# A change to a kernel

A Trainium2 kernel in raw Bass. Each change is traced through the code before it is run; then its result is given, and at the end why.

## The inputs

From the reference program:

~~~python
kernel_name = 'mk_early_fusion_d1_tok_img4096_r4_9c5c8c'
~~~

The reference program's inputs, by name, type and shape:

~~~text
x: float32 [16, 128, 64, 2]
txt: float32 [16, 77, 1024]
L0_tok_log_dt: float32 [128]
L0_tok_B: float32 [128, 64, 2]
L0_tok_inv_A_real: float32 [128, 64]
L0_tok_A_imag: float32 [128, 64]
L0_attn_Wqkv: float32 [1024, 1088]
L0_attn_Wo: float32 [1024, 1024]
L0_ffn_base_W: float32 [1024, 1024]
L0_ffn_base_b: float32 [1024]
L0_ffn_router_W: float32 [15, 1024]
L0_ffn_router_b: float32 [15]
L0_ffn_A: float32 [8, 16, 1024]
L0_ffn_B: float32 [8, 1024, 16]
L0_ffn_expert_map: int32 [15]
~~~

## The kernel

This version passes the check below. Parts that the changes do not touch are left out, as marked.

~~~python
import math
from contextlib import ExitStack
import numpy as np
import concourse.bass as bass
from concourse import mybir
F32, F32R, I32 = mybir.dt.float32, mybir.dt.float32r, mybir.dt.int32
ALU, ACT, AX = mybir.AluOpType, mybir.ActivationFunctionType, mybir.AxisListType
SEQS, CH, STATES = 16, 128, 64
TXT, DM = 77, 1024
S = CH + TXT
TOK = SEQS * S
HEADS, HD = 32, 32
KC = DM // 128
EXPERTS, RANK, ROUTES = 8, 16, 15
ER = EXPERTS * RANK
EPS = 1e-5
AH = DM // 128
ROUND = 1.5 * 2.0 ** 23
TWO_PI = 6.28318
HCH = 16
MIX_STEPS = CH // HCH
# ... lines 22 to 24 left out
SLOTS = 9
BANKS = 3
GH = 8
# ... lines 28 to 36 left out
NEWTON = 3
# ... lines 38 to 41 left out
def wait_apart(eng, sem, count, met, met_count=1):
# ... lines 43 to 48 left out
class Chain:
    def __init__(self, eng, sem, base=0, met=None):
        self.eng, self.sem, self.base, self.n, self.met = eng, sem, base, 0, met
    def issued(self, ins):
        self.n += 1
        ins.then_inc(self.sem, 1)
    def wait(self, apart=False):
        if apart:
            wait_apart(self.eng, self.sem, self.base + self.n, self.met)
        else:
            self.eng.wait_ge(self.sem, self.base + self.n)
    def done(self, ins, apart=False):
        self.n += 1
        ins.then_inc(self.sem, 1)
        if apart:
            wait_apart(self.eng, self.sem, self.base + self.n, self.met)
        else:
            self.eng.wait_ge(self.sem, self.base + self.n)
RSQRT_LINKS = 1 + 3 * NEWTON
def rsqrt_step(nc, k, y, v, t):
    if k == 0:
        return nc.vector.tensor_scalar(y.bitcast(I32), v.bitcast(I32), -0.5, RSQRT_GUESS, ALU.mult, ALU.add)
    if k % 3 == 1:
        return nc.vector.tensor_tensor(t, y, y, ALU.mult)
    if k % 3 == 2:
        return nc.vector.scalar_tensor_tensor(out=t, in0=t, scalar=-0.5, in1=v, op0=ALU.mult, op1=ALU.mult)
    return nc.vector.scalar_tensor_tensor(out=y, in0=t, scalar=1.5, in1=y, op0=ALU.add, op1=ALU.mult)
# ... lines 76 to 82 left out
    link(v.scalar_tensor_tensor(out=r, in0=n, scalar=-0.693359375, in1=x, op0=ALU.mult, op1=ALU.add))
    link(v.scalar_tensor_tensor(out=r, in0=n, scalar=0.693359375 - math.log(2.0), in1=r, op0=ALU.mult, op1=ALU.add))
    link(v.tensor_scalar(y, r, 1.0 / 5040, None, ALU.mult))
    for k in (6, 5, 4, 3, 2, 1):
        link(v.scalar_tensor_tensor(out=y, in0=y, scalar=1.0 / math.factorial(k), in1=r, op0=ALU.add, op1=ALU.mult))
    link(v.tensor_scalar(n.bitcast(I32), n, 2.0 ** 23, 127 * 2.0 ** 23, ALU.mult, ALU.add))
    link(v.scalar_tensor_tensor(out=y, in0=y, scalar=1.0, in1=n, op0=ALU.add, op1=ALU.mult))
def mixer_block(nc, ctx, io, W):
    def sb(name, shape, dt=F32):
        return ctx.enter_context(nc.sbuf_tensor(name, shape, dt))
    def sem(name):
        return ctx.enter_context(nc.semaphore(name))
    xre, xim = sb("xre", [128, CH, SEQS]), sb("xim", [128, CH, SEQS])
    par = sb("par", [128, 5, CH])
    bvals, avals, phase = sb("bvals", [128, 128]), sb("avals", [128, AH]), sb("phase", [128, 6])
    small = sb("small", [128, 6, CH])
    tab = sb("tab", [128, 4, CH, AH])
    turn_b, mag_b = (W["ht"][:, 2 * i:2 * i + 2, :].rearrange("p s d -> p (s d)").rearrange("p (h b) -> p h b", h=HCH) for i in range(2))
# ... lines 101 to 112 stand in the diff
    ph_ready, sin_ready, tab_ready = sem("ph_ready"), sem("sin_ready"), sem("tab_ready")
# ... lines 114 to 120 stand in the diff
    TH, F_D, SIN1, SIN2, T0, T1, T2, T3, INV, T4 = (early[:, i] for i in range(10))
    DT_ARE, PAIR0, PAIR1 = small[:, 0:2], early[:, 4:6], early[:, 6:8]
    G1, G2 = tab[:, 0], tab[:, 3]
    PIECES = KC + 1
    h_rows = io["h_dram"].rearrange("(c s) (a b) -> a c s b", s=S, b=128)
    def piece(dst, k):
        return dst[:, k * DM:(k + 1) * DM]
# ... lines 128 to 133 stand in the diff
            halves = (slice(0, 64), slice(64, 128))
            sp.dma_start(par[:], io["par"]).then_inc(par_loaded, 16)
            for dst, name in ((bvals, "bvals"), (avals, "avals"), (phase, "phase")):
                sp.dma_start(dst[:], io[name]).then_inc(steps_loaded, 16)
            for dst, name in ((xre, "x_re"), (xim, "x_im")):
# ... lines 139 to 172 stand in the diff
            sp.wait_ge(w2_copied, 32)
            sp.wait_ge(ident_loaded, 16)
        @block.scalar
        def _(act):
# ... lines 177 to 182 left out
            for i in (1, 2):
                act.wait_ge(ph_ready, 1 + i)
                nc.scalar.activation(tab[:, i], tab[:, i], ACT.Sin, scale=-TWO_PI, bias=phase[:, 2 * i + 1:2 * i + 2]).then_inc(sin_ready, 1)
# ... lines 186 to 189 left out
            def magnitudes(step):
                if step == 0:
# ... lines 192 to 230 stand in the diff
            link, free = one.done, one.issued
            v = nc.vector
# ... lines 233 to 240 left out
            v.scalar_tensor_tensor(out=F_D, in0=F_D, scalar=ROUND, in1=TURNS, op0=ALU.subtract, op1=ALU.subtract).then_inc(ph_ready, 1)
            dve.wait_ge(steps_loaded, 16 * STEPS_LOADS)
            tb, ab = TURNS.unsqueeze(2).to_broadcast((128, CH, AH)), avals[:].unsqueeze(1).to_broadcast((128, CH, AH))
            link(v.tensor_tensor(tab[:, 0], tb, ab, ALU.mult))
            for i in (1, 2):
                link(v.tensor_scalar(tab[:, i], tab[:, 0], phase[:, 2 * i:2 * i + 1], ROUND, ALU.add, ALU.add))
                v.scalar_tensor_tensor(out=tab[:, i], in0=tab[:, i], scalar=ROUND, in1=tab[:, 0], op0=ALU.subtract, op1=ALU.subtract).then_inc(ph_ready, 1)
            dve.wait_ge(re_ready, 1)
# ... lines 249 to 255 stand in the diff
                    dve.wait_ge(frac_ready, step)
                link(v.tensor_tensor(turn_b[:], TURNS[:, hs].unsqueeze(2).to_broadcast((128, HCH, 128)),
                                     bvals[:].unsqueeze(1).to_broadcast((128, HCH, 128)), ALU.mult))
# ... lines 259 to 262 left out
                v.scalar_tensor_tensor(out=q, in0=q, scalar=ROUND, in1=turn_b[:], op0=ALU.subtract, op1=ALU.subtract).then_inc(frac_ready, 1)
# ... lines 264 to 293 left out
            def tables(part, link, free):
# ... lines 295 to 305 left out
                v.scalar_tensor_tensor(out=G2[:, hs], in0=td, scalar=-1.0, in1=te, op0=ALU.mult, op1=ALU.subtract).then_inc(tab_ready, 1)
            dve.wait_ge(sin_ready, 5)
            tables(0, link, free)
            for step in range(MIX_STEPS):
# ... lines 310 to 314 left out
                dve.wait_ge(tab_ready, 1 if step < MIX_STEPS // 2 else 2)
                if step == 0:
                    one.wait()
                    dve.wait_ge(x_loaded, 16 * X_LOADS)
                v.tensor_tensor(X[:, step % 2], xre[:, hs].unsqueeze(2).to_broadcast((128, HCH, AH, SEQS)),
# ... lines 320 to 349 stand in the diff
                    if j % 4 == 3:
                        last.then_inc(mix_done, 1)
def attention_block(nc, ctx, io, W):
    def sb(name, shape, dt=F32):
        return ctx.enter_context(nc.sbuf_tensor(name, shape, dt))
    def pb(name, shape):
        return ctx.enter_context(nc.psum_tensor(name, shape, F32))
    def sem(name):
        return ctx.enter_context(nc.semaphore(name))
# ... lines 359 to 361 left out
    ht = W["ht"]
# ... lines 363 to 373 left out
    P = sb("P", [128, 2, GH, CH + S])
# ... lines 375 to 382 left out
    const_loaded, const_ready = sem("att_const_loaded"), sem("att_const_ready")
    h_loaded = W["h_loaded"]
    chain = sem("att_dve_chain")
    xn_ready = sem("xn_ready")
# ... lines 387 to 398 left out
    ta_hi, ta_lo, half_done, half_read, res_stored = sem("ta_hi"), sem("ta_lo"), sem("half_done"), sem("half_read"), sem("res_stored")
# ... lines 400 to 402 left out
    MAIN = [("q", 0), ("q", 1), ("q", 2), "kv", ("q", 3), ("q", 4), ("q", 5), ("q", 6), ("q", 7)]
    Q_SLOT = [MAIN.index(("q", k)) for k in range(KC)]
    KV_SLOT = MAIN.index("kv")
    MAIN_BANK = [0, 1, 0, 1, 0, 1, 0, 1, 2]
    VT_BANK = 2
    V_SLOT = 6
    LN_SLOT = SLOTS - 1
    LN_AT, LN_BANK, FIRST_BANK = [0, 1, 3, 4, 6, 8, 10, 12], [0, 1, 0, 1, 1, 1, 1, 1], [i % BANKS for i in range(KC)]
    def ln_chunk(slot, i, after):
        at = (slot - LN_SLOT) % SLOTS * GH + i - after
        return LN_AT.index(at) if at in LN_AT else None
# ... lines 414 to 422 left out
    def att_unit(slot, lag):
        for back in range(2):
            if slot + back * SLOTS - lag in SCORE_SLOT:
                return back, SCORE_SLOT.index(slot + back * SLOTS - lag)
# ... lines 427 to 439 stand in the diff
        at = GH * slot + i - OUT_FROM - after
        return (at // KC, at % KC) if 0 <= at < HALVES * KC else (None, None)
    def part_of(w, n):
        if MAIN[n] == "kv":
            return w[:, KC * DM:(KC + 1) * DM].rearrange("p (k m) -> p k m", k=KC)
# ... lines 445 to 448 left out
    def half_of(x, half):
        return x[:, half * KC // 2:(half + 1) * KC // 2, :]
# ... lines 451 to 457 left out
        for slot in range(SLOTS):
# ... lines 459 to 467 left out
    with nc.Block() as block:
        @block.sync
        def _(sp):
            def load_h(p, s):
                c, t0, n = TILES[s]
                r0 = p * PT + (c * S + t0)
                sp.dma_start(ht[0:n, s, :], io["h_dram"][bass.ds(r0, n), :]).then_inc(h_loaded[s], 16)
            def stack_q(p, k):
                g, r = k // 2, k % 2
                wait_apart(sp, main_read, SLOTS * p + Q_SLOT[k] + 1, const_loaded, 32)
                wait_count(sp, scores_done, 64 * p + 16 * g - 16)
                for row, src in ((0, q_hi), (HD, q_hi), (2 * HD, q_lo)):
                    sp.dma_start(Qs[row:row + HD, g % 2, 4 * r:4 * r + 4, :].bitcast(F32),
                                 src[:, r, :].bitcast(F32)).then_inc(q_stacked[r], 16)
# ... lines 482 to 486 left out
            def load_wo(n):
                if n >= WO_RING:
                    sp.wait_ge(wo_lo, 2 * (n - WO_RING + 1))
                if MAIN[n] == "kv":
                    src = io["BT"].rearrange("p (k m) -> p k m", k=KC)
                else:
                    j = MAIN[n][1]
                    src = io["Wo"][j]
                sp.dma_start(wo_stage(n), src).then_inc(wo_loaded[n], 16)
            def load_at(t, par, done):
                sp.dma_start(W["at"][:, par], io["att_dram"].rearrange("(k p) t -> p k t", p=128)[:, :, t * 128:(t + 1) * 128]).then_inc(done, 16)
            def load_res(t):
                sp.dma_start(ht[:, RES_SLOT[t], :], io["h_dram"][t * 128:(t + 1) * 128, :]).then_inc(res_loaded[t], 16)
            def store_res(t):
                sp.wait_ge(half_read, 2 * t + 2)
                sp.dma_start(io["h_dram"][t * 128:(t + 1) * 128, :], ht[:, RES_SLOT[t], :]).then_inc(res_stored, 16)
            def body(p, first, last):
                for slot, main, sj, tj, aj in slots(p, first, last):
# ... lines 505 to 517 left out
                        for t in range(2):
                            load_at(t, t, ta_loaded[t])
                    if last is True and slot == 8:
# ... lines 521 to 538 stand in the diff
                    if slot == 0 and not first:
                        stack_q(p - 1, 7)
# ... lines 541 to 552 left out
        def _(pe):
            def scores(p, j, i):
                g, b = j // 2, j % 2
                if i == 0:
                    for q in q_stacked:
                        pe.wait_ge(q, 16 * STACKS * (4 * p + g + 1))
                    if j == 0:
                        pe.wait_ge(main_read, SLOTS * p + KV_SLOT + 1)
# ... lines 561 to 568 left out
            def turn(p, j, i):
# ... lines 570 to 572 left out
                bank, src = pt[i % 2], P[:, j % 2, i, :]
                nc.tensor.transpose(bank[:, 0:CH], src[:, 0:CH], ident[:])
                nc.tensor.transpose(bank[:, CH:S], src[0:TXT, CH:2 * CH], ident[0:TXT, 0:TXT])
                nc.tensor.transpose(bank[0:TXT, S:S + TXT], src[0:TXT, 2 * CH:CH + S],
                                    ident[0:TXT, 0:TXT]).then_inc(transposed, 1)
# ... lines 578 to 596 left out
            def turn_ln(p, i):
                banks = banks_of(p)
                if i == 0:
                    pe.wait_ge(xn_ready, 4 * p + 4)
                if banks[i] in banks[:i]:
                    pe.wait_ge(ln_read, KC * p + max(k for k in range(i) if banks[k] == banks[i]) + 1)
                else:
                    wait_count(pe, main_read, SLOTS * p - 2 + banks[i])
                for s, (c, t0, n) in enumerate(TILES):
                    at = c * S + t0
                    last = nc.tensor.transpose(pr[banks[i]][:, at:at + n], ht[0:n, s, i * 128:(i + 1) * 128], ident[0:n, 0:n])
                last.then_inc(ln_turned, 1)
            def turn_v(p):
                wait_apart(pe, main_read, SLOTS * p, const_ready)
# ... lines 611 to 615 left out
            def main_step(p, slot, what, i):
                if i == 0:
# ... lines 618 to 625 left out
                    else:
                        pe.wait_ge(main_read, SLOTS * p + slot - 1)
# ... lines 628 to 630 left out
                if what == "kv":
                    last = three(out, wkv, slice(0, 128), i)
                else:
                    last = three(out, wq, slice(128 * what[1], 128 * what[1] + 128), i)
                if i == KC - 1:
                    last.then_inc(main_done, 1)
            def out_step(half, k):
# ... lines 638 to 644 stand in the diff
                        pe.wait_ge(main_read, SLOTS * PAIRS - 2 + half)
                    else:
                        pe.wait_ge(half_read, half - BANKS + 1)
                cols = slice(512 * (half % 2), 512 * (half % 2) + 512)
                for m, (a, b) in enumerate(((0, 0), (0, 1), (1, 0))):
                    last = nc.tensor.matmul(pr[half % BANKS][:, 0:512], aT[t % 2][a][:, k, :], wq[b][:, k, cols],
# ... lines 651 to 670 left out
            pe.wait_ge(const_ready, 1)
# ... lines 672 to 675 left out
        def _(act):
            def exp_head(p, j, i):
                act.wait_ge(scores_biased, 64 * p + 8 * j + i + 1)
                for t, (rows, cols) in enumerate(((slice(0, CH), slice(0, CH)), (slice(0, TXT), slice(CH, CH + S)))):
                    at = (rows, j % 2, i // 4, t, slice(i % 4, i % 4 + 1))
# ... lines 681 to 683 left out
            def a_hi(t):
# ... lines 685 to 687 left out
                nc.scalar.activation(aT[t % 2][0], W["at"][:, t % 2], ACT.Copy).then_inc(ta_hi, 1)
            def hi_ln(p, i):
                act.wait_ge(ln_turned, KC * p + i + 1)
                nc.scalar.activation(xT[0][:, i, :], pr[banks_of(p)[i]][:, 0:PT], ACT.Copy).then_inc(ln_hi, 1)
            def hi_part(p, slot):
                what, src = MAIN[slot], pr[MAIN_BANK[slot]]
                act.wait_ge(main_done, SLOTS * p + slot + 1)
                if what == "kv":
# ... lines 696 to 700 left out
                    nc.scalar.activation(vT[96:128, :], src[96:128, 0:PT], ACT.Copy).then_inc(main_hi, 1)
                else:
                    k = what[1]
                    wait_count(act, q_stacked[k % 2], 16 * STACKS * (4 * p + k // 2))
                    nc.scalar.activation(q_hi[:, k % 2, :], src[:, 0:PT], ACT.Copy, scale=-SCALE).then_inc(main_hi, 1)
            def body(p, first, last):
                for slot, main, sj, tj, aj in slots(p, first, last):
                    for i in range(GH):
# ... lines 709 to 718 left out
                        if k is not None:
                            act.wait_ge(wo_loaded[k // 2], 16)
                            nc.scalar.activation(half_of(part_of(W["wq_hi"], k // 2), k % 2), half_of(wo_stage(k // 2), k % 2),
                                                 ACT.Copy).then_inc(wo_hi, 1)
                        if last is None and GH * slot + i in A_HI_AT:
                            a_hi(A_HI_AT.index(GH * slot + i))
                        if i == 6 and aj is not None:
# ... lines 726 to 728 left out
                            nc.scalar.activation(att[:, j % 2].rearrange("p c t -> p (c t)"), av[:, 0:2 * S], ACT.Copy).then_inc(att_copied, 1)
            act.wait_ge(const_ready, 1)
# ... lines 731 to 734 left out
        def _(pool):
            def body(p, first, last):
                for slot, main, sj, tj, aj in slots(p, first, last):
                    for unit, half in ((tj, 1), (sj, 0)):
# ... lines 739 to 741 left out
                        pool.wait_ge(recip_done, 16 * q + 2 * j + half + 1)
                        for t, (n, cols) in enumerate(((CH, slice(0, CH)), (TXT, slice(CH, CH + S)))):
                            w = P[0:n, j % 2, 4 * half:4 * half + 4, cols]
                            r = rden[0:n, j % 2, half, t, :].unsqueeze(2).to_broadcast((n, 4, cols.stop - cols.start))
                            lastp = nc.gpsimd.tensor_tensor(w, w, r, ALU.mult)
                        lastp.then_inc(probs_ready, 1)
# ... lines 748 to 753 stand in the diff
            visit(body)()
        RECIP_AT = (5, 2)
# ... lines 756 to 762 stand in the diff
            def bias_head(p, j, i):
                wait_apart(dve, scores_done, 64 * p + 8 * j + i + 1, const_loaded, 32)
                for t, (n, cols, m) in enumerate(((CH, slice(0, CH), slice(CH, 2 * CH)), (TXT, slice(CH, CH + S), slice(0, S)))):
                    lastv = v.tensor_tensor_reduce(P[0:n, j % 2, i, cols], sc[i % 2][0:n, cols], mask[0:n, m], 1.0, 3.0e38,
                                                   ALU.add, ALU.min, nmax[0:n, j % 2, i // 4, t, i % 4:i % 4 + 1])
                lastv.then_inc(scores_biased, 1)
            def recip(p, j, half):
                dve.wait_ge(exp_done, 64 * p + 8 * j + 4 * half + 4)
                v.reciprocal(rden[:, j % 2, half], den[:, j % 2, half]).then_inc(recip_done, 1)
            def copy_turned(p, j, i):
                dve.wait_ge(transposed, 64 * p + 8 * j + i + 1)
# ... lines 774 to 782 stand in the diff
                dve.wait_ge(res_loaded[t], 16)
                v.tensor_tensor(ht[:, RES_SLOT[t], cols], pr[half % BANKS][:, 0:512], ht[:, RES_SLOT[t], cols], ALU.add).then_inc(half_read, 1)
            def lo_ln(p, i):
                dve.wait_ge(ln_hi, KC * p + i + 1)
                v.tensor_tensor(xT[1][:, i, :], pr[banks_of(p)[i]][:, 0:PT], xT[0][:, i, :].bitcast(F32), ALU.subtract).then_inc(ln_read, 1)
            def lo_part(p, slot):
                what, src = MAIN[slot], pr[MAIN_BANK[slot]]
                dve.wait_ge(main_hi, SLOTS * p + slot + 1)
                if what == "kv":
                    rows = src[HD:2 * HD, 0:PT].rearrange("p (b t) -> p b t", b=2)
                    for var in range(2):
                        at = Ks[HD:2 * HD, var, :, 0:S]
                        lastv = v.tensor_tensor(at, rows, at.bitcast(F32), ALU.subtract)
                    lastv.then_inc(main_read, 1)
                else:
                    k = what[1]
                    v.scalar_tensor_tensor(out=q_lo[:, k % 2, :], in0=src[:, 0:PT], scalar=-SCALE,
                                           in1=q_hi[:, k % 2, :].bitcast(F32), op0=ALU.mult, op1=ALU.subtract).then_inc(main_read, 1)
            def copy_v(p):
                dve.wait_ge(vt_turned, p + 1)
                wait_count(dve, av_done, 8 * p)
                src = pr[VT_BANK][:, 0:128].rearrange("p (b t d) -> p b t d", b=2, t=2)
                v.tensor_copy(V0[:], src[:, :, 0, :])
                v.tensor_copy(V1[0:TXT], src[0:TXT, :, 1, :]).then_inc(vt_read, 1)
            def ln_stats(p, step, link):
                s, part = step // 3, step % 3
                n = TILES[s][2]
                if part == 0:
                    dve.wait_ge(h_loaded[s], 16 * (p + 1))
                if part < 2:
                    link.issued(v.bn_stats(stats[0:n, s, part, :], ht[0:n, s, 512 * part:512 * part + 512]))
                else:
                    link.wait(apart=link.met is not None)
                    link.issued(v.bn_aggr(mv[0:n, s, :], stats[0:n, s].rearrange("p a b -> p (a b)")))
            def ln_rstd(step, link):
                link.wait()
                if step == 0:
# ... lines 820 to 833 stand in the diff
                        if chunk is not None and pair is not None:
                            lo_ln(pair, chunk)
# ... lines 836 to 843 left out
                        k = wo_piece(last, slot, i, LO_AFTER)
                        if k is not None:
# ... lines 846 to 853 stand in the diff
                            recip(*tj, 1)
                        if i == RECIP_AT[0] and sj is not None:
                            recip(*sj, 0)
                        if last is False:
                            turn = GH * slot + i
# ... lines 859 to 867 left out
                        if turning is not None:
                            copy_turned(*turning, (i + 4) % GH)
            v.memset(den[:], 1.0)
            v.memset(mv[:], 1.0)
# ... lines 872 to 884 stand in the diff
                lo_ln(0, i)
            visit(body)()
def mlp_block(nc, ctx, io, W):
    def sb(name, shape, dt=F32):
        return ctx.enter_context(nc.sbuf_tensor(name, shape, dt))
    def pb(name):
        return ctx.enter_context(nc.psum_tensor(name, [128, 512], F32))
    def sem(name):
        return ctx.enter_context(nc.semaphore(name))
    ident = W["ident"]
    PIECES = KC + 2
    COLS = ARW + DM
    TURN_AT = 5
    CHUNKS = [(0, 390), (390, 780), (780, COLS)]
    w_hi, w_lo = sb("w2_hi", [128, KC, COLS], F32R), sb("w2_lo", [128, KC, COLS], F32R)
    def w2_part(w, k):
        if k < KC:
            return w[:, k, ARW:COLS]
        half = (k - KC) * KC // 2
# ... lines 904 to 907 left out
    def part(hi_lo, off, n, w):
# ... lines 909 to 912 left out
    base_b, rout_b = W["ht"][:, 3, :], sb("rout_b", [128, ROUTES])
    emap, emapf, sel_map = sb("emap", [128, ROUTES], I32), sb("emapf", [128, ROUTES]), sb("sel_map", [128, EXPERTS, ROUTES])
    at, a_loaded = W["at"], W["a_loaded"]
    aT = [sb("aT_hi", [128, 2, KC, 128], F32R), sb("aT_lo", [128, 2, KC, 128], F32R)]
# ... lines 917 to 926 left out
    OUT_AT = [(max(lo, ARW) - lo, slice(max(lo, ARW) - ARW, hi - ARW)) for lo, hi in CHUNKS]
    const_loaded, w_loaded = sem("mlp_const_loaded"), [sem(f"w2_loaded{i}") for i in range(PIECES)]
    hi_split, lo_split = sem("w2_hi_done"), sem("w2_lo_done")
    r_loaded = [sem("r_loaded0"), sem("r_loaded1")]
    a_hi, a_lo, wo_done, wo_read = sem("a_hi"), sem("a_lo"), sem("wo_done"), sem("wo_read")
# ... lines 932 to 935 left out
    base_done, first_read, out_ready, setup, chain = sem("base_done"), sem("b0_read"), sem("out_ready"), sem("mlp_setup"), sem("mlp_chain")
# ... lines 937 to 955 left out
    with nc.Block() as block:
        @block.sync
        def _(sp):
            def load_att(t, par, n):
                wait_count(sp, a_lo, t - 1)
                sp.dma_start(at[:, par, :, 0:n], io["att_dram"].rearrange("(k p) t -> p k t", p=128)[:, :, bass.ds(row0(t), n)]).then_inc(a_loaded[par], 16)
# ... lines 962 to 966 left out
            for k in range(PIECES):
                sp.dma_start(raw(k), srcs[k]).then_inc(w_loaded[k], 16)
# ... lines 969 to 972 left out
            def body(t, par, half_t, n, n1, n2):
                if n2 and attends(t + 2):
                    load_att(t + 2, par, n2)
                if n2 and not attends(t + 2):
                    if t + 2 == FULL:
                        sp.wait_ge(out_stored[par], 16 * half_t)
                    else:
                        sp.wait_ge(a_lo, t + 1)
# ... lines 981 to 1048 left out
        def _(act):
            def x_hi(t, n):
                for half in range(2):
                    act.wait_ge(xT_done, 2 * t + half + 1)
                    src = x_ps[half][:, :].rearrange("p (q t) -> p q t", q=4)[:, :, 0:n]
# ... lines 1054 to 1087 left out
        def _(dve):
# ... lines 1089 to 1107 left out
            def x_lo(t, n, half):
                dve.wait_ge(xT_hi, 2 * t + half + 1)
                src = x_ps[half][:, :].rearrange("p (q t) -> p q t", q=4)[:, :, 0:n]
                c = slice(4 * half, 4 * half + 4)
                v.tensor_tensor(xT[1][:, c, 0:n], src, xT[0][:, c, 0:n].bitcast(F32), ALU.subtract).then_inc(xT_lo, 1)
            def add_base(t, par, n, i):
                at_col, cols = OUT_AT[i]
# ... lines 1115 to 1134 left out
            def body(t, par, half_t, n, n1, n2):
# ... lines 1136 to 1142 left out
                v.tensor_tensor(zT[1][:, 0:n], z_ps[:, 0:n], zT[0][:, 0:n].bitcast(F32), ALU.subtract).then_inc(zT_lo, 1)
# ... lines 1144 to 1158 left out
            for k in range(PIECES):
                dve.wait_ge(hi_split, k + 1)
                v.tensor_tensor(w2_part(w_lo, k), raw(k), w2_part(w_hi, k).bitcast(F32), ALU.subtract).then_inc(lo_split, 1)
# ... lines 1162 to 1171 left out
def build(nc, io):
    with ExitStack() as whole:
        W = {"ident": whole.enter_context(nc.sbuf_tensor("ident", [128, 128], F32))}
        W["ht"] = whole.enter_context(nc.sbuf_tensor("ht", [128, 4, DM], F32))
        W["h_loaded"] = [whole.enter_context(nc.semaphore(f"h_loaded{i}")) for i in range(4)]
        for n in ("wq_hi", "wq_lo"):
            W[n] = whole.enter_context(nc.sbuf_tensor(n, [128, (KC + 1) * DM], F32R))
        with ExitStack() as ctx:
            mixer_block(nc, ctx, io, W)
        W["at"] = whole.enter_context(nc.sbuf_tensor("at", [128, 2, KC, 128], F32))
        W["a_loaded"] = [whole.enter_context(nc.semaphore(f"a_loaded{i}")) for i in range(2)]
# ... lines 1183 to 1193 left out
    for slot in range(2):
# ... lines 1195 to 1217 left out
def kernel(**inputs):
# ... lines 1219 to 1221 left out
    x, wqkv = g["x"], g["L0_attn_Wqkv"]
    arw = np.zeros((DM, 144), np.float32)
    arw[:, 0:ER] = g["L0_ffn_A"].reshape(ER, DM).T
    arw[:, ER:ER + ROUTES] = g["L0_ffn_router_W"].T
    laid = {
        "x_re": x[..., 0].transpose(2, 1, 0),
        "x_im": x[..., 1].transpose(2, 1, 0),
# ... lines 1229 to 1235 stand in the diff
        "router_b": g["L0_ffn_router_b"],
        "ARW": arw.reshape(KC, 128, 144).transpose(1, 0, 2),
        "BT": g["L0_ffn_B"].transpose(0, 2, 1).reshape(ER, DM),
# ... lines 1239 to 1242 left out
    arrays, io = {}, {}
    for name, a in laid.items():
        a = np.ascontiguousarray(a)
        arrays[f"in_{name}"] = a
# ... lines 1247 to 1252 stand in the diff
    build(nc, io)
    r = run_bass_kernel_spmd(nc, [arrays], core_ids=[0])
    return r.results[0]["out_0"].reshape(SEQS, S, DM)
~~~

## The check

Each version is built for the chip and then run in the instruction-level simulator with its race detector on. The run must end, and the outputs must be finite and agree with the reference within bounds. A version can fail by a data race, a semaphore race, a deadlock, NaN or inf, wrong values, a read of memory that it has not written, or a refusal by the build. The simulator fills memory that was never written with NaN and refuses most reads of bytes that still belong to an earlier tile.

## Change 1, to the kernel above

~~~diff
--- before.py
+++ after.py
@@ -101,12 +101,11 @@
     Q = sb("Q", [128, QRING, HCH, 128])
     X, X2 = sb("X", [128, 2, HCH, AH, SEQS]), sb("X2", [128, 2, HCH, AH, SEQS])
     Y = sb("Y", [128, 2, HCH, 128])
-    stage = sb("w_stage", [128, 2, DM])
     BANKS_STEP = HCH // 4
     ps = [ctx.enter_context(nc.psum_tensor(f"mix_ps{i}", [128, 4, 128], F32)) for i in range(2 * BANKS_STEP)]
     par_loaded, steps_loaded, x_loaded = sem("par_loaded"), sem("steps_loaded"), sem("x_loaded")
     ident_loaded, txt_copied = sem("ident_loaded"), sem("txt_copied")
-    w_loaded = [sem("w_loaded0"), sem("w_loaded1")]
+    w_loaded, wqkv_copied = [sem(f"w_loaded{i}") for i in range(3)], sem("wqkv_copied")
     w_hi, w_lo = sem("w_hi"), sem("w_lo")
     chain, mag_ready = sem("mix_dve_chain"), sem("mag_ready")
     re_ready, tanh_ready, base_turns = sem("re_ready"), sem("tanh_ready"), sem("base_turns")
@@ -114,7 +113,7 @@
     frac_ready, wave_ready = sem("frac_ready"), sem("wave_ready")
     q_ready, x2_ready, x_ready = sem("q_ready"), sem("x2_ready"), sem("x_ready")
     mix_done, y_copied = sem("mix_done"), sem("y_copied")
-    y_stored, w2_copied = sem("y_stored"), sem("w2_copied")
+    y_stored, w2_copied = [sem("y_stored0"), sem("y_stored1")], sem("w2_copied")
     LDT_IAR, BRE, BIM, AIM = par[:, 0:2], par[:, 2], par[:, 3], par[:, 4]
     DT, ARE, RE, TURNS, DRE, DIM_ = (small[:, i] for i in range(6))
     early = X2[:, 1].rearrange("p h a c -> p (h a c)")[:, 0:10 * CH].rearrange("p (i h) -> p i h", h=CH)
@@ -128,6 +127,14 @@
     STORED_STEP = 16 * AH
     STEPS_LOADS, X_LOADS = 3, 4
     LAST, QUARTERS = MIX_STEPS - 1, 4
+    FINE = LAST - 1
+    Q_PARTS = FINE + 2 * QUARTERS
+    SP_LAST = 2
+    scratch = tab[:, 1].rearrange("p h a -> p (h a)")
+    st = scratch[:, 0:24].rearrange("p (c a b) -> p c a b", c=2, a=2)
+    mvt = scratch[:, 24:28].rearrange("p (c a) -> p c a", c=2)
+    rs, rt, ve = (scratch[:, 28 + 2 * i:30 + 2 * i] for i in range(3))
+    txt_done = sem("txt_done")
     with nc.Block() as block:
         @block.sync
         def _(sp):
@@ -139,34 +146,26 @@
                 for half in halves:
                     sp.dma_start(dst[half], io[name]).then_inc(x_loaded, 16)
             sp.dma_start(W["ident"][:], io["ident"]).then_inc(ident_loaded, 16)
-            def load_piece(k):
-                if k >= 2:
-                    sp.wait_ge(w_lo, k - 1)
-                if k < KC:
-                    sp.dma_start(stage[:, k % 2, :], io["Wqkv"][k * 128:(k + 1) * 128, 0:DM]).then_inc(w_loaded[k % 2], 64)
-                else:
-                    kv = stage[:, k % 2, :].rearrange("p (k m) -> p k m", m=128)
-                    src = io["Wqkv"][:, DM:DM + 2 * HD].rearrange("(k p) m -> p k m", p=128)
-                    for q in range(4):
-                        sp.dma_start(kv[:, :, q * HD:(q + 1) * HD],
-                                     src[:, :, (q // 3) * HD:(q // 3 + 1) * HD]).then_inc(w_loaded[k % 2], 16)
-            load_piece(0)
-            load_piece(1)
+            sp.dma_start(io["wqkv_dram"], io["Wqkv"]).then_inc(wqkv_copied, 16)
             sp.dma_start(io["h_dram"].rearrange("(c s) d -> c s d", s=S)[:, CH:S, :], io["txt"]).then_inc(txt_copied, 16)
             for step in range(MIX_STEPS):
-                if step + 2 < PIECES:
-                    load_piece(step + 2)
+                if step == 0:
+                    sp.wait_ge(wqkv_copied, 16)
+                    for n in range(PIECES // 3):
+                        cols = slice(3 * n * DM, (3 * n + 3) * DM)
+                        sp.dma_start(W["wq_lo"][:, cols].bitcast(F32), io["wqkv_dram"][:, cols]).then_inc(w_loaded[n], 16)
                 if step == 1:
                     for dst, name in (("base_dram", "base_WT"), ("arw_dram", "ARW")):
                         sp.dma_start(io[dst], io[name]).then_inc(w2_copied, 16)
-                if step == MIX_STEPS - 1:
-                    sp.wait_ge(q_ready, LAST + QUARTERS)
+                if step == FINE:
+                    sp.wait_ge(q_ready, Q_PARTS)
                     for c in range(2):
                         sp.dma_start(W["ht"][0:TXT, 2 * c + 1, :], io["txt"][c]).then_inc(W["h_loaded"][2 * c + 1], 16)
                 sp.wait_ge(y_copied, step + 1)
-                for a in range(AH if step < LAST else AH // 2):
-                    sp.dma_start(h_rows[a][:, step * HCH:(step + 1) * HCH, :], Y[a * SEQS:(a + 1) * SEQS, step % 2]).then_inc(y_stored, 16)
-            sp.wait_ge(y_stored, STORED_STEP * MIX_STEPS)
+                for a in range(AH if step < LAST else SP_LAST):
+                    sp.dma_start(h_rows[a][:, step * HCH:(step + 1) * HCH, :], Y[a * SEQS:(a + 1) * SEQS, step % 2]).then_inc(y_stored[step % 2], 16)
+            for q in y_stored:
+                sp.wait_ge(q, STORED_STEP * MIX_STEPS // 2)
             for c in range(2):
                 sp.dma_start(W["ht"][0:CH, 2 * c, :], io["h_dram"][c * S:c * S + CH, :]).then_inc(W["h_loaded"][2 * c], 16)
             sp.wait_ge(txt_copied, 16)
@@ -192,39 +191,37 @@
                     act.wait_ge(ph_ready, 4)
                     nc.scalar.activation(tab[:, 3], tab[:, 3], ACT.Exp).then_inc(sin_ready, 1)
                 else:
-                    act.wait_ge(q_ready, step)
+                    act.wait_ge(q_ready, step if step < LAST else FINE + QUARTERS)
                 for j in range(HCH):
                     h = step * HCH + j
                     last = nc.scalar.activation(mag_b[:, j, :], bvals[:], ACT.Exp, scale=RE[:, h:h + 1])
                     if j == HCH - 1 or (step == LAST and j % 4 == 3):
                         last.then_inc(mag_ready, 1)
             def hi_piece(k):
-                act.wait_ge(w_loaded[k % 2], 64 * (k // 2 + 1))
-                nc.scalar.activation(piece(W["wq_hi"], k), stage[:, k % 2, :], ACT.Copy).then_inc(w_hi, 1)
+                act.wait_ge(w_loaded[k // 3], 16)
+                nc.scalar.activation(piece(W["wq_hi"], k), piece(W["wq_lo"], k).bitcast(F32), ACT.Copy).then_inc(w_hi, 1)
             def copy_out(step):
                 if step == 1:
                     act.wait_ge(tab_ready, 2)
                 elif step >= 2:
-                    act.wait_ge(y_stored, STORED_STEP * (step - 1))
+                    act.wait_ge(y_stored[step % 2], STORED_STEP * (step // 2))
                 for q in range(BANKS_STEP):
                     act.wait_ge(mix_done, step * BANKS_STEP + q + 1)
                     last = nc.scalar.activation(Y[:, step % 2, 4 * q:4 * q + 4, :], ps[step % 2 * BANKS_STEP + q][:], ACT.Copy)
                 last.then_inc(y_copied, 1)
             for step in range(MIX_STEPS):
-                if step == LAST:
-                    hi_piece(PIECES - 1)
                 for part in ((wave, magnitudes) if step % 2 == 0 or step == LAST else (magnitudes, wave)):
                     part(step)
-                if step == 0:
-                    hi_piece(0)
-                if step < LAST:
-                    hi_piece(step + 1)
+                if 2 <= step < LAST:
+                    hi_piece(step - 2)
                 if step >= 1:
                     copy_out(step - 1)
+            for k in range(LAST - 2, PIECES):
+                hi_piece(k)
             copy_out(LAST)
             act.wait_ge(y_copied, MIX_STEPS)
-            for a in range(AH // 2, AH):
-                act.dma_start(h_rows[a][:, LAST * HCH:CH, :], Y[a * SEQS:(a + 1) * SEQS, LAST % 2]).then_inc(y_stored, 16)
+            for a in range(SP_LAST, AH):
+                act.dma_start(h_rows[a][:, LAST * HCH:CH, :], Y[a * SEQS:(a + 1) * SEQS, LAST % 2]).then_inc(y_stored[LAST % 2], 16)
         @block.vector
         def _(dve):
             one = Chain(dve, chain)
@@ -249,7 +246,7 @@
             v.tensor_tensor(tab[:, 3], RE.unsqueeze(2).to_broadcast((128, CH, AH)), ab, ALU.mult).then_inc(ph_ready, 1)
             def lo_piece(k):
                 dve.wait_ge(w_hi, k + 1)
-                v.tensor_tensor(piece(W["wq_lo"], k), stage[:, k % 2, :], piece(W["wq_hi"], k).bitcast(F32), ALU.subtract).then_inc(w_lo, 1)
+                v.tensor_tensor(piece(W["wq_lo"], k), piece(W["wq_lo"], k).bitcast(F32), piece(W["wq_hi"], k).bitcast(F32), ALU.subtract).then_inc(w_lo, 1)
             def fraction(step, link):
                 hs = slice(step * HCH, (step + 1) * HCH)
                 if step >= 1:
@@ -320,30 +317,42 @@
                                 G1[:, hs].unsqueeze(3).to_broadcast((128, HCH, AH, SEQS)), ALU.mult).then_inc(x_ready, 1)
                 v.tensor_tensor(X2[:, step % 2], xim[:, hs].unsqueeze(2).to_broadcast((128, HCH, AH, SEQS)),
                                 G2[:, hs].unsqueeze(3).to_broadcast((128, HCH, AH, SEQS)), ALU.mult).then_inc(x2_ready, 1)
-                lo_piece(step)
-                if step == LAST:
-                    lo_piece(PIECES - 1)
                 dve.wait_ge(wave_ready, step + 1)
-                for r in range(QUARTERS if step == LAST else 1):
-                    part = slice(4 * r, 4 * r + 4) if step == LAST else slice(0, HCH)
-                    dve.wait_ge(mag_ready, step + r + 1)
+                for r in range(QUARTERS if step >= FINE else 1):
+                    part = slice(4 * r, 4 * r + 4) if step >= FINE else slice(0, HCH)
+                    dve.wait_ge(mag_ready, (step + r if step == LAST else step) + 1)
                     v.tensor_tensor(Q[:, step % QRING, part], Q[:, step % QRING, part], mag_b[:, part], ALU.mult).then_inc(q_ready, 1)
                 if step == 0:
                     tables(1, link, free)
                     one.wait()
+            for k in range(PIECES):
+                lo_piece(k)
+            for c in range(2):
+                dve.wait_ge(W["h_loaded"][2 * c + 1], 16)
+                x = W["ht"][0:TXT, 2 * c + 1, :]
+                free(v.bn_stats(st[0:TXT, c, 0, :], x[:, 0:512]))
+                link(v.bn_stats(st[0:TXT, c, 1, :], x[:, 512:1024]))
+                link(v.bn_aggr(mvt[0:TXT, c, :], st[0:TXT, c].rearrange("p a b -> p (a b)")))
+            link(v.tensor_scalar(ve[0:TXT], mvt[0:TXT, :, 1], EPS, None, ALU.add))
+            for k in range(RSQRT_LINKS):
+                link(rsqrt_step(nc, k, rs[0:TXT], ve[0:TXT], rt[0:TXT]))
+            for c in range(2):
+                x = W["ht"][0:TXT, 2 * c + 1, :]
+                v.tensor_scalar(x, x, mvt[0:TXT, c, 0:1], rs[0:TXT, c:c + 1], ALU.subtract, ALU.mult).then_inc(txt_done, 1)
+            dve.wait_ge(txt_done, 2)
         @block.tensor
         def _(pe):
             for step in range(MIX_STEPS):
                 pe.wait_ge(x_ready, step + 1)
                 pe.wait_ge(x2_ready, step + 1)
-                if step < LAST:
+                if step < FINE:
                     pe.wait_ge(q_ready, step + 1)
                 if step >= 2:
                     pe.wait_ge(y_copied, step - 1)
                 for j in range(HCH):
                     out = ps[step % 2 * BANKS_STEP + j // 4][:, j % 4, :]
-                    if step == LAST and j % 4 == 0:
-                        pe.wait_ge(q_ready, step + j // 4 + 1)
+                    if step >= FINE and j % 4 == 0:
+                        pe.wait_ge(q_ready, FINE + (step - FINE) * QUARTERS + j // 4 + 1)
                     for x, first in ((X, True), (X2, False)):
                         last = nc.tensor.matmul(out, x[:, step % 2, j].rearrange("p a c -> p (a c)"),
                                                 Q[:, step % QRING, j, :], start=first, stop=not first)
@@ -427,13 +436,13 @@
         return None
     WO_PIECES = len(MAIN)
     WO_RING = 4
-    SPLIT_AT = [GH * (n + 2) + 2 + 3 * h for n in range(7) for h in range(2)] + [GH * SLOTS + 2 * n for n in range(4)]
+    SPLIT_AT = [GH * (n + 1) + 4 + 3 * h for n in range(WO_PIECES - 1) for h in range(2)] + [GH * SLOTS + 1, GH * SLOTS + 3]
     LO_AFTER = 2
     def wo_piece(last, slot, i, after=0):
         turn = GH * slot + i - after + (GH * SLOTS if last is None else 0)
         return SPLIT_AT.index(turn) if last in (True, None) and turn in SPLIT_AT else None
     OUT_FROM, HALVES = 4, 2 * EARLY
-    A_HI_AT, A_LO_AT = [0, 12, 28], [1, 14, 30]
+    A_HI_AT, A_LO_AT = [0, 12, 28], [2, 14, 30]
     RES_SLOT = [1, 2, 3]
     aT = [[w[:, :, r * 128:(r + 1) * 128] for w in xT] for r in range(2)]
     def out_half(slot, i, after=0):
@@ -521,18 +530,18 @@
                         sp.wait_ge(wo_lo, 12)
                         load_res(0)
                     if last is None and slot == 1:
-                        sp.wait_ge(ta_lo, 1)
+                        sp.wait_ge(ta_lo, 2)
                         load_at(2, 0, ta_loaded[2])
                         sp.wait_ge(wo_lo, 16)
                         for t in (1, 2):
                             load_res(t)
                     if last is None and slot == 3:
                         store_res(0)
-                        sp.wait_ge(ta_lo, 2)
+                        sp.wait_ge(ta_lo, 4)
                         load_at(EARLY + 1, 1, W["a_loaded"][1])
                     if last is None and slot == 5:
                         store_res(1)
-                        sp.wait_ge(ta_lo, 3)
+                        sp.wait_ge(ta_lo, 6)
                         load_at(EARLY, 0, W["a_loaded"][0])
                     if main is not None and slot >= 1 and isinstance(MAIN[slot - 1], tuple):
                         stack_q(p, MAIN[slot - 1][1])
@@ -638,7 +647,7 @@
                 t = half // 2
                 if k == 0:
                     if half % 2 == 0:
-                        pe.wait_ge(ta_lo, t + 1)
+                        pe.wait_ge(ta_lo, 2 * t + 2)
                     if half < 2:
                         pe.wait_ge(wo_lo, (10, 2 * WO_PIECES)[half])
                     if half < BANKS:
@@ -748,6 +757,7 @@
             nc.gpsimd.memset(Ks[:].bitcast(F32), 0.0).then_inc(rows_ready, 1)
             pool.wait_ge(rows_ready, 1)
             pool.wait_ge(const_loaded, 32)
+            pool.wait_ge(xn_ready, 4)
             nc.gpsimd.tensor_copy(Ks[96:100], crow[96:100, 16:16 + 4 * (S + 1)].rearrange("p (v b t) -> p v b t", v=2, b=2)).then_inc(rows_ready, 1)
             nc.gpsimd.tensor_copy(Qs[96:100].rearrange("p s h t -> p (s h) t"),
                                   crow[96:100, 0:16].unsqueeze(2).to_broadcast((4, 16, PT))).then_inc(rows_ready, 1)
@@ -756,7 +766,7 @@
         LO_AT, KV_LO_AT = 1, 3
         STATS_AT, RSTD_RATE = 14, 1
         APPLY_AT, APPLY_EVERY = 38, 1
-        CHAINS = 8 + 4 + 1 + RSQRT_LINKS
+        CHAINS, TEXT_CHAINS = 8 + 4 + 1 + RSQRT_LINKS, 4 + 2
         @block.vector
         def _(dve):
             v = nc.vector
@@ -774,9 +784,10 @@
                 if i == 0:
                     wait_count(dve, av_done, 8 * p + j - 1)
                 v.tensor_copy(PTR[:, j % 2, i, :], pt[i % 2][:, 0:S + TXT]).then_inc(pT_copied, 1)
-            def a_lo(t):
+            def a_lo(t, half):
                 dve.wait_ge(ta_hi, t + 1)
-                v.tensor_tensor(aT[t % 2][1], W["at"][:, t % 2], aT[t % 2][0].bitcast(F32), ALU.subtract).then_inc(ta_lo, 1)
+                v.tensor_tensor(half_of(aT[t % 2][1], half), half_of(W["at"][:, t % 2], half), half_of(aT[t % 2][0], half).bitcast(F32),
+                                ALU.subtract).then_inc(ta_lo, 1)
             def add_half(half):
                 t, cols = half // 2, slice(512 * (half % 2), 512 * (half % 2) + 512)
                 dve.wait_ge(half_done, half + 1)
@@ -820,14 +831,14 @@
                     link.issued(v.tensor_scalar(veps[:], mv[:, :, 1], EPS, None, ALU.add))
                 else:
                     link.issued(rsqrt_step(nc, step - 1, rstd[:], veps[:], rtmp[:]))
-            def ln_apply(p, s, link):
+            def ln_apply(p, s, link, tiles=1):
                 n = TILES[s][2]
                 if s == 0:
                     link.wait()
                 v.tensor_scalar(ht[0:n, s, :], ht[0:n, s, :], mv[0:n, s, 0:1], rstd[0:n, s:s + 1],
-                                ALU.subtract, ALU.mult).then_inc(xn_ready, 1)
+                                ALU.subtract, ALU.mult).then_inc(xn_ready, tiles)
             def body(p, first, last):
-                link = Chain(dve, chain, CHAINS * (p + 1) if last is False else 0, const_ready)
+                link = Chain(dve, chain, CHAINS * (p + 1) - TEXT_CHAINS if last is False else 0, const_ready)
                 for slot, main, sj, tj, aj in slots(p, first, last):
                     for i in range(GH):
                         chunk, pair = ln_chunk(slot, i, 2), ln_pair(p, slot, first, last)
@@ -846,8 +857,9 @@
                             dve.wait_ge(wo_hi, k + 1)
                             hi, lo = (half_of(part_of(W[w], k // 2), k % 2) for w in ("wq_hi", "wq_lo"))
                             v.tensor_tensor(lo, half_of(wo_stage(k // 2), k % 2), hi.bitcast(F32), ALU.subtract).then_inc(wo_lo, 1)
-                        if last is None and GH * slot + i in A_LO_AT:
-                            a_lo(A_LO_AT.index(GH * slot + i))
+                        for half in range(2):
+                            if last is None and GH * slot + i - half in A_LO_AT:
+                                a_lo(A_LO_AT.index(GH * slot + i - half), half)
                         if last is None and out_half(slot, i, 1)[1] == KC - 1:
                             add_half(out_half(slot, i, 1)[0])
                         if i == RECIP_AT[1] and tj is not None:
@@ -872,13 +884,13 @@
             for bank in pt:
                 v.memset(bank[:, 0:S + TXT], 0.0)
             link = Chain(dve, chain)
-            for s in (1, 3, 0, 2):
+            for s in (0, 2):
                 for part in range(3):
                     ln_stats(0, 3 * s + part, link)
             for step in range(RSQRT_LINKS + 1):
                 ln_rstd(step, link)
-            for s in range(4):
-                ln_apply(0, s, link)
+            for s in (0, 2):
+                ln_apply(0, s, link, 2)
             dve.wait_ge(const_loaded, 32)
             v.memset(PTR[:, 0, 0, 0:1], 0.0).then_inc(const_ready, 1)
             for i in range(KC):
@@ -1229,7 +1241,9 @@
         "txt": g["txt"],
         "par": np.concatenate([np.stack([np.broadcast_to(g["L0_tok_log_dt"], (64, CH)), g["L0_tok_inv_A_real"].T,
                                          g["L0_tok_B"][..., 0].T, g["L0_tok_B"][..., 1].T, g["L0_tok_A_imag"].T], 1)] * 2, 0),
-        "Wqkv": np.concatenate([wqkv[:, 0:DM].reshape(DM, KC, 4, HD).transpose(0, 1, 3, 2).reshape(DM, DM), wqkv[:, DM:]], 1),
+        "Wqkv": np.concatenate([wqkv[:, 0:DM].reshape(KC, 128, KC, 4, HD).transpose(1, 0, 2, 4, 3).reshape(128, KC * DM),
+                                wqkv[:, [*[DM + i % HD for i in range(3 * HD)], *range(DM + HD, DM + 2 * HD)]]
+                                .reshape(KC, 128, 128).transpose(1, 0, 2).reshape(128, DM)], 1),
         "Wo": g["L0_attn_Wo"].reshape(KC, 128, KC, 128).transpose(2, 1, 0, 3),
         "base_WT": g["L0_ffn_base_W"].T,
         "base_b": g["L0_ffn_base_b"],
@@ -1247,6 +1261,7 @@
         io[name] = nc.dram_tensor(f"in_{name}", a.shape, mybir.dt.from_np(a.dtype), kind="ExternalInput").ap()
     io["h_dram"] = nc.dram_tensor("h_dram", (TOK, DM), F32, kind="Internal").ap()
     io["att_dram"] = nc.dram_tensor("att_dram", (DM, TOK), F32, kind="Internal").ap()
+    io["wqkv_dram"] = nc.dram_tensor("wqkv_dram", (128, (KC + 1) * DM), F32, kind="Internal").ap()
     io["base_dram"] = nc.dram_tensor("base_dram", (DM, DM), F32, kind="Internal").ap()
     io["arw_dram"] = nc.dram_tensor("arw_dram", (128, KC, ARW), F32, kind="Internal").ap()
     io["out"] = nc.dram_tensor("out_0", (TOK, DM), F32, kind="ExternalOutput").ap()
~~~

### Trace

1. Hunks in order.
 - Mixer allocation: `stage` goes. `w_loaded` becomes three semaphores, `wqkv_copied` and `txt_done` are new, and `y_stored` becomes two. `FINE` = 6, `Q_PARTS` = 6+8 = 14, `SP_LAST` = 2. `scratch` views `tab[:, 1]`.
 - SP: a DRAM copy to `wqkv_dram`, then three loads into `wq_lo`; the text loads move to step 6; stores split by parity.
 - ACT: new `magnitudes` wait, `hi_piece` source and placement, `copy_out` wait, six last stores.
 - DVE: in-place `lo_piece` after the loop, quarters in steps 6 and 7, text layernorm. PE: quarter waits from step 6.
 - Attention: new `SPLIT_AT`, `A_LO_AT`, doubled `ta_lo`, a pool wait on `xn_ready`, `TEXT_CHAINS`, pair 0 statistics for tiles 0 and 2 only, `then_inc(xn_ready, tiles)`.
 - Host: new `Wqkv` layout and one DRAM tensor.

2. Do the host bytes match? Old rows were d = (k,p), columns (group, HD, 4). The new transpose(1,0,2,4,3) of (k,p,g,r,h) gives (p,k,g,h,r), so piece k holds the same columns at k*DM. For kv the old code placed K at q = 0,1,2 and V at q = 3, 32 columns each. The new index list is 96 columns of `DM + i % HD`, then V, rearranged to (p,k,m). Both agree.

3. Weight path. SP waits `wqkv_copied` 16 before reading `wqkv_dram`, so the DRAM read is ordered on completion. Loads n = 0,1,2 cover pieces 0-2, 3-5, 6-8; `act.wait_ge(w_loaded[k // 3], 16)` selects the right one. ACT runs pieces 0..4 at steps 2..6, then `range(5, 9)`: nine, each once. DVE waits `w_hi` k+1 before overwriting `wq_lo` piece k, which orders it after ACT's read and, through ACT, after the DMA. Input and output coincide element for element, so the in-place subtract has no shifted overlap. The F32 DMA into an F32R buffer through bitcast has the form of the `Qs` load, which also feeds the PE. The removed `w_lo` waits protected `stage`, which is gone.

4. Quarter counts. `q_ready`: steps 0..5 give 6, step 6 gives 7..10, step 7 gives 11..14. PE at step 6 waits 6+0+1..4 = 7..10; at step 7, 6+4+1..4 = 11..14. `mag_ready`: steps 0..6 give 1..7, step 7 gives 8..11. DVE waits 7 for all r at step 6 and 8+r at step 7. ACT overwrites `mag_b` for step 7 after `FINE + QUARTERS` = 10, when step 6's last quarter has read it; for step 6 it waits 6. These agree.

5. Stores. `copy_out(2)` waits `y_stored[0]` 128*1 (step 0). `copy_out(3)` waits `y_stored[1]` 128. Step 6 waits 384 (steps 0,2,4) and step 7 waits 384 (steps 1,3,5). No later store of the same parity can be in flight then, since it needs the copy itself; partial completions therefore cannot fill the count. At the end each parity has 4*128 = 512, with step 7 as 2 SP plus 6 ACT stores; SP waits 128*8//2 = 512.

6. Could SP's earlier wait on 14 lock? At step 6 SP has issued stores of steps 0..5. DVE step 7 needs `mag_ready` from ACT step 7, which waits `q_ready` 10. ACT reaches it after `copy_out(5)`, needing `y_stored[1]` 256 (steps 1,3), already issued. `copy_out(6)` comes after `magnitudes(7)` and needs step 4's stores. Nothing before `q_ready` 14 needs step 6's stores. The unseen lines 310-314 may hold ring waits; those cannot be quoted.

7. Text loads write `ht[0:77, 1]` (inside `turn_b`) and `ht[0:77, 3]` (inside `mag_b`). At 14 all quarters have read `mag_b`; each followed `wave_ready`, behind the fraction operations that read `turn_b`. No race shows.

8. Text layernorm scratch. `tab[:, 1]` was used by `tables`, whose last call ends with `one.wait()` at step 0; the X products read planes 0 and 3 only. Statistics use 24 columns, means 4, then three pairs up to 34, within 1024. First `free`, then `link` waits the chain over both `bn_stats`; `bn_aggr`, the EPS add and ten rsqrt steps are all linked, so the Trainium skill's warning in its VectorE page about stale per-partition scalars is met. Both pointer scalars are fp32 and start at partition 0. `h_loaded` 16 gates the read, and `txt_done` 2 closes the writes before the attention block.

9. Pair 0 in attention. Tiles 0 and 2 add 2 each to `xn_ready`, reaching the 4 that `turn_ln(0)` waits for; later tiles add 1. The summary page of the Trainium skill says compute semaphores step by 1. Is +2 refused? `then_inc` takes a count, and the skill states no encoding limit for it; this remains a residual risk. Chain count: 2*3 + 1 + 10 = 17; `CHAINS` - 6 = 23 - 6 = 17, and for p = 1 it is 40 = 17+23. `mv` tiles 1 and 3 hold the memset 1.0, so the shared rsqrt is finite. Pair 1 statistics wait `h_loaded` 32, still right since the first loads made 16. The residual is reloaded from `h_dram`, so normalising `ht` early loses nothing.

10. Pool's wait on `xn_ready` 4: DVE reaches it from `h_loaded` and its own chain, with no printed wait on `rows_ready`. No cycle shows.

11. `SPLIT_AT`: 12,15,20,23,...,68,71,73,75, eighteen entries. Piece n is replaced from slot n+1, i = 4, and `hi_part`'s `main_done` wait must come earlier on ACT; its call sits in lines 709-718, which are left out. DVE's `lo_part` positions 1 and 3 suggest ACT has already passed it. DVE at +2: the last True body ends at 70; in the tail, turn 1 maps to 71, then 75 and 77 at i = 3 and 5. All 18 are covered. The calls of `load_wo` are in lines 505-517, unseen, so whether piece 0 is loaded without needing ACT past turn 12 cannot be shown.

12. `ta_lo`: halves at 2,3; 14,15; 30,31 count to 2, 4, 6. PE waits 2t+2, SP 2, 4, 6 before refilling `at`. Half slices are 0:4 and 4:8 of eight. `a_hi` at 0, 12, 28 precedes. Half 0 of the output needs pieces 0,1,2,4, the last of them fifth in order, so `wo_lo` 10; half 1 needs 18. Consistent.

13. Weighing: every printed count, view and order agrees. The riskiest new access is the text DMA over `turn_b` and `mag_b`, closed by `sp.wait_ge(q_ready, Q_PARTS)`. What remains is the earlier `SPLIT_AT` against unseen load calls, and the +2 increment. The forecast is that this version passes.

Verdict before the run: it passes the check (chance of passing: 80 in 100).

### Result

The version passed the check. It also gave the right result on a Trainium2 chip.

## Why change 1 passed

A near version failed with a semaphore race:

~~~text
SemaphoreRace: Activation (I-255) waits for semaphore $130 y_stored >= 128, which can be met by SP (I-68) (incremented it to 16), SP (I-69) (incremented it to 32), SP (I-70) (incremented it to 48), SP (I-71) (incremented it to 64), SP (I-72) (incremented it to 80), SP (I-73) (incremented it to 96), SP (I-74) (incremented it to 112), SP (I-75) (incremented it to 128) and also by SP (I-79) (incremented it to 144), SP (I-80) (incremented it to 160), SP (I-81) (incremented it to 176), SP (I-82) (incremented it to 192), SP (I-83) (incremented it to 208), SP (I-84) (incremented it to 224), SP (I-85) (incremented it to 240), SP (I-86) (incremented it to 256): on hardware the wait may pass after eit [cut]
~~~

From that version to this one (the hunks that bear on the fault; 2 others are left out):

~~~diff
--- before.py
+++ after.py
@@ -114,5 +114,5 @@
     q_ready, x2_ready, x_ready = sem("q_ready"), sem("x2_ready"), sem("x_ready")
     mix_done, y_copied = sem("mix_done"), sem("y_copied")
-    y_stored, w2_copied = sem("y_stored"), sem("w2_copied")
+    y_stored, w2_copied = [sem("y_stored0"), sem("y_stored1")], sem("w2_copied")
     LDT_IAR, BRE, BIM, AIM = par[:, 0:2], par[:, 2], par[:, 3], par[:, 4]
     DT, ARE, RE, TURNS, DRE, DIM_ = (small[:, i] for i in range(6))
@@ -164,6 +164,7 @@
                 sp.wait_ge(y_copied, step + 1)
                 for a in range(AH if step < LAST else SP_LAST):
-                    sp.dma_start(h_rows[a][:, step * HCH:(step + 1) * HCH, :], Y[a * SEQS:(a + 1) * SEQS, step % 2]).then_inc(y_stored, 16)
-            sp.wait_ge(y_stored, STORED_STEP * MIX_STEPS)
+                    sp.dma_start(h_rows[a][:, step * HCH:(step + 1) * HCH, :], Y[a * SEQS:(a + 1) * SEQS, step % 2]).then_inc(y_stored[step % 2], 16)
+            for q in y_stored:
+                sp.wait_ge(q, STORED_STEP * MIX_STEPS // 2)
             for c in range(2):
                 sp.dma_start(W["ht"][0:CH, 2 * c, :], io["h_dram"][c * S:c * S + CH, :]).then_inc(W["h_loaded"][2 * c], 16)
@@ -204,5 +205,5 @@
                     act.wait_ge(tab_ready, 2)
                 elif step >= 2:
-                    act.wait_ge(y_stored, STORED_STEP * (step - 1))
+                    act.wait_ge(y_stored[step % 2], STORED_STEP * (step // 2))
                 for q in range(BANKS_STEP):
                     act.wait_ge(mix_done, step * BANKS_STEP + q + 1)
@@ -221,5 +222,5 @@
             act.wait_ge(y_copied, MIX_STEPS)
             for a in range(SP_LAST, AH):
-                act.dma_start(h_rows[a][:, LAST * HCH:CH, :], Y[a * SEQS:(a + 1) * SEQS, LAST % 2]).then_inc(y_stored, 16)
+                act.dma_start(h_rows[a][:, LAST * HCH:CH, :], Y[a * SEQS:(a + 1) * SEQS, LAST % 2]).then_inc(y_stored[LAST % 2], 16)
         @block.vector
         def _(dve):
~~~

`Y` has two slots, so `copy_out(2)` may overwrite slot 0 only after step 0's eight stores have landed. SP does not wait on its own stores between steps, so step 1's stores can be in flight with them.

In the near version both steps raise one semaphore. The message shows `y_stored >= 128` on ACT being reachable by I-68 to I-75 (8 × 16 = 128, step 0) and also by I-79 to I-86 (up to 256, step 1). A mixture could reach 128 with slot 0 still being read. The rule is stated by the message and by the Trainium skill's DMA page: two DMAs in flight that share a semaphore can fill each other's count.

`.then_inc(y_stored[step % 2], 16)` with `act.wait_ge(y_stored[step % 2], STORED_STEP * (step // 2))` removes the mixture. The next store of that parity needs `y_copied`, which this copy raises, so exactly 128 × (step // 2) increments can exist when the wait is met.

The kernel before the change also had one counter. There ACT waited in `hi_piece(step + 1)`, before `copy_out(step - 1)`, for a load that SP queued behind the stores of step `step - 2`. That interleaving likely satisfied the checker; the change removes it by loading all weights at step 0.

The trace in hindsight. The forecast was right. Step 5 decided it: "No later store of the same parity can be in flight then" holds in the near version too, but there stores of the other parity raise the same semaphore; one semaphore per parity makes the property sufficient.

Step 11 has two false counts. "the last True body ends at 70" should be 69 (64 + 7 − 2), with 70 first in the tail. "75 and 77 at i = 3 and 5" should be 73 and 75 (72 + 3 − 2, 72 + 5 − 2). All eighteen entries are still covered. Its "Piece n is replaced from slot n+1, i = 4" holds only for pieces 0 to 7: piece 8 starts at 73, which is i = 1 of the first tail slot.

Step 11 also rested on left-out `load_wo` calls, and step 6 set unseen lines aside; the pass settles both, and the doubt in step 9 over the increment of 2. Step 9's 17 and 40 recount correctly.

To carry over. When a change moves loads out from between stores that share a completion semaphore, recheck each partial-count wait: list every DMA that can be in flight at it, and confirm that only those it means can fill the count.
